# A change to a kernel

A Trainium2 kernel in raw Bass. Each change is traced through the code before it is run; then its result is given, and at the end why.

## The inputs

From the reference program:

~~~python
kernel_name = 'mk_xattn_ffn_d2_seqx_r4_c004b9'
~~~

The reference program's inputs, by name, type and shape:

~~~text
x: float32 [16, 256, 256]
ctx_1024: float32 [16, 77, 256]
L0_xattn_ln1_g: float32 [256]
L0_xattn_ln1_b: float32 [256]
L0_xattn_ln2_g: float32 [256]
L0_xattn_ln2_b: float32 [256]
L0_xattn_Wq: float32 [256, 1024]
L0_xattn_Wkv: float32 [256, 2048]
L0_xattn_Wo: float32 [1024, 256]
L0_ffn_W1: float32 [8, 256, 1024]
L0_ffn_b1: float32 [8, 1024]
L0_ffn_W2: float32 [8, 1024, 256]
L0_ffn_b2: float32 [8, 256]
L0_ffn_Wr: float32 [256, 8]
L0_ffn_br: float32 [8]
L0_ffn_gamma: float32 [256]
L0_ffn_beta: float32 [256]
L1_xattn_wq: float32 [256, 256]
L1_xattn_bq: float32 [256]
L1_xattn_wk: float32 [256, 256]
L1_xattn_bk: float32 [256]
L1_xattn_wv: float32 [256, 256]
L1_xattn_bv: float32 [256]
L1_xattn_wo: float32 [256, 256]
L1_xattn_bo: float32 [256]
L1_ffn_w1: float32 [1024, 256]
L1_ffn_conv_w: float32 [1024, 1, 3]
L1_ffn_conv_b: float32 [1024]
L1_ffn_w2: float32 [256, 1024]
~~~

## The kernel

This version passes the check below. Parts that the changes do not touch are left out, as marked.

~~~python
from contextlib import ExitStack
import concourse.bass as bass
from concourse import mybir
F32 = mybir.dt.float32
BF16 = mybir.dt.bfloat16
U32 = mybir.dt.uint32
ALU = mybir.AluOpType
ACT = mybir.ActivationFunctionType
AX = mybir.AxisListType
P = 128
B, S, D = 16, 256, 256
C = 77
DC = D // P
TT = S // P
H0, DH0 = 16, 64
INNER = H0 * DH0
PAIRS = H0 // 2
UNITS = H0 * TT
KEYS = S + C
KT = 3
KP = KEYS // KT
E, F, TOPK = 8, 1024, 2
FT = F // P
H1, DH1 = 16, 16
HT = D // P
HH = H1 // HT
EPS = 1e-5
# ... lines 28 to 35 stand in the diff
BANK_S, BANK_PT, BANK_PV, BANK_PJ = (0, 1), 2, 3, 4
HIGH_VALUES_AT = (2, 6, 10)
# ... lines 38 to 50 left out
        self.sem, self.per = sem, per
    def at(self, b, n):
        return b * self.per + n
def first(b):
    return isinstance(b, int) and b == 0
def turns(eng, turn):
    turn(0, front=True, chain=False, tail=False, ahead=True)
    turn(1, front=True, chain=True, tail=False, ahead=True)
    with eng.Fori(2, B - 1) as b:
        turn(b, front=True, chain=True, tail=True, ahead=True)
    turn(B - 1, front=True, chain=True, tail=True, ahead=False)
    turn(B, front=False, chain=True, tail=True, ahead=False)
    turn(B + 1, front=False, chain=False, tail=True, ahead=False)
def build(nc, x, ctx_in, ln1_g, ln1_b, ln2_g, ln2_b, Wq, Wkv, Wo, W1, b1, W2, b2, Wr, br, gamma, beta,
          wq, bq, wk, bk, wv, bv, wo, bo, fw1, conv_w, conv_b, fw2, out):
    assert KT * KP == KEYS and KP <= P
    with ExitStack() as stack:
# ... lines 68 to 71 left out
        def signal(name, per):
            return Signal(sem(name), per)
        wq0 = sb("wq0", [P, DC, INNER])
        wkv0 = sb("wkv0", [P, DC, 2 * INNER])
        wo0 = sb("wo0", [P, PAIRS, D])
# ... lines 77 to 84 left out
        wvT = sb("wvT", [P, DC, D]); woT = sb("woT", [P, DC, D])
        f1T = sb("f1T", [P, DC, F], BF16)
        f2T = sb("f2T", [P, FT, D], BF16)
        cw = sb("cw", [P, FT, 3]); cb = sb("cb", [P, FT])
# ... lines 89 to 106 left out
        aT = sb("aT", [P, PAIRS, S])
# ... lines 108 to 112 left out
        x1 = sb("x1", [P, TT, D]); y1 = sb("y1", [P, TT, D]); yT = sb("yT", [P, DC, S])
# ... lines 114 to 116 left out
        k1 = sb("k1", [P, HT, C])
        k1d = sb("k1d", [P, HT, HH, C])
        v1 = sb("v1", [C, H1, DH1 + 1])
# ... lines 120 to 129 left out
        hb = sb("hb", [P, FT, S + 2])
# ... lines 131 to 134 left out
        cv = hT[:, 0, :, :]
# ... lines 136 to 141 left out
        stb2 = hT[:, 1, :, :].rearrange("p a n -> p (a n)").bitcast(BF16)[:, 0:FT * D]
        ps = stack.enter_context(nc.psum_tensor("ps", [P, 8, 512], F32))
        psb = ps[:, :, :].rearrange("p a n -> p (a n)").bitcast(BF16).rearrange("p (a n) -> p a n", a=8)
        ld = {n: sem(f"ld_{n}") for n in ("vec", "w0", "l1", "ffn", "bias")}
# ... lines 146 to 152 left out
        kvT_ready = signal("kvT_ready", 1); cT_ready = signal("cT_ready", 1); k1d_ready = signal("k1d_ready", 1)
        v_done = signal("v_done", 2 * KT); v_ready = signal("v_ready", 2 * KT)
        q_done = signal("q_done", PAIRS); q_ready = signal("q_ready", PAIRS)
        k_done = signal("k_done", PAIRS); k_ready = signal("k_ready", PAIRS)
        score_done = signal("score_done", UNITS); max_ready = signal("max_ready", UNITS)
        exp_ready = signal("exp_ready", UNITS); pt_done = signal("pt_done", UNITS); pt_ready = signal("pt_ready", UNITS)
# ... lines 159 to 165 stand in the diff
        gap_ready = signal("gap_ready", 1); egap_ready = signal("egap_ready", 1)
        wtop_ready = signal("wtop_ready", 1); wB_done = signal("wB_done", 1); wB_ready = signal("wB_ready", 1)
# ... lines 168 to 173 left out
        moe_done = signal("moe_done", TOPK); b2_done = signal("b2_done", 1)
        var2_ready = signal("var2_ready", 3); rstd2_ready = signal("rstd2_ready", 3)
# ... lines 176 to 182 stand in the diff
        qx_ready = signal("qx_ready", 1); dg_ready = signal("dg_ready", 2)
        qxT_done = signal("qxT_done", 1); qxT_ready = signal("qxT_ready", 1)
        sB_done = signal("sB_done", 2); sB_ready = signal("sB_ready", 2)
        f1_done = signal("f1_done", 4); hb_ready = signal("hb_ready", 4); tap_ready = signal("tap_ready", 4)
        conv_ready = signal("conv_ready", 4); silu_ready = signal("silu_ready", 4)
# ... lines 188 to 196 left out
        def walk(b, front, chain, tail, ahead, slot, chain_part):
            for s in range(SLOTS):
                def part(s=s):
                    for c in range(PARTS):
# ... lines 201 to 204 left out
                slot(b, s, front, chain, ahead, part)
        @block.sync
        def _(sp):
# ... lines 208 to 211 left out
            with nc.allow_non_contiguous_dma(reason="small vectors laid out one feature per partition"):
# ... lines 213 to 221 left out
                sp.dma_start(wo0[:, :, :], Wo.rearrange("(j p) n -> p j n", p=P)).then_inc(ld["w0"], 16)
                sp.dma_start(wr[:, :, :], Wr.rearrange("(c p) n -> p c n", p=P)).then_inc(ld["w0"], 16)
                sp.dma_start(brow[:, :], row(br)).then_inc(ld["bias"], 16)
                sp.dma_start(cw[:, :, :], conv_w.rearrange("(j p) a k -> p j (a k)", p=P)).then_inc(ld["bias"], 16)
                sp.dma_start(cb[:, :], conv_b.rearrange("(j p) -> p j", p=P)).then_inc(ld["bias"], 16)
                for dst, src in ((gammaB, gamma), (betaB, beta), (boB, bo), (bvB, bv)):
                    sp.dma_start(dst[:, :], row(src).to_broadcast([P, D])).then_inc(ld["bias"], 16)
                for dst, src in ((bqp, bq), (bkp, bk)):
                    sp.dma_start(dst[:, :], src.rearrange("(t p) -> p t", p=P)).then_inc(ld["bias"], 16)
# ... lines 231 to 254 left out
        def _(pool):
# ... lines 256 to 265 left out
            pool.affine_select(out=own[:, :], in_=own[:, :], compare_op=ALU.is_ge, fill=0.0,
                               base=0, pattern=[[-DH1, HH]], channel_multiplier=1).then_inc(consts_made, 1)
            pool.wait_ge(consts_made, 4)
            pool.affine_select(out=own[:, :], in_=own[:, :], compare_op=ALU.is_ge, fill=0.0,
                               base=DH1 - 1, pattern=[[DH1, HH]], channel_multiplier=-1).then_inc(consts_made, 1)
            pool.memset(V[:, :, :, DH0:DH0 + 1], 1.0).then_inc(consts_made, 1)
            pool.memset(v1[:, :, DH1:DH1 + 1], 1.0).then_inc(consts_made, 1)
            pool.memset(hb[:, :, 0:1], 0.0).then_inc(consts_made, 1)
            pool.memset(hb[:, :, S + 1:S + 2], 0.0).then_inc(consts_made, 1)
            pool.memset(mv[:, :, :], 1.0).then_inc(consts_made, 1)
            pool.wait_ge(consts_made, CONSTS)
            pool.wait_ge(ld["bias"], 16 * 9)
# ... lines 278 to 284 left out
                pool.tensor_copy(kvT[:, :, :], kvTn[:, :, :]).then_inc(kvT_ready.sem, 1)
            def slot(b, s, front, chain, ahead, part):
# ... lines 287 to 293 stand in the diff
                    pool.tensor_copy(xres[:, :, :], xin[:, :, :]).then_inc(xres_ready.sem, 1)
                    pool.wait_ge(kvc_ready.sem, kvc_ready.at(b, 1))
                    pool.nop(nofuse=True)
                    pool.tensor_copy(cT[:, :, :], cTn[:, :, :]).then_inc(cT_ready.sem, 1)
                if ahead and s == NEXT_STATS_AT:
                    input_norm(b + 1)
                if ahead and s == NEXT_K_AT - 2:
                    pool.wait_ge(k_done.sem, k_done.at(b, PAIRS))
# ... lines 302 to 305 left out
                if chain and s == 1:
                    pool.wait_ge(k1v1_ready.sem, k1v1_ready.at(b - 1, 1))
                    for g in range(HT):
                        ins = pool.tensor_tensor(k1d[:, g, :, :], k1[:, g, :].unsqueeze(1).to_broadcast([P, HH, C]),
                                                 own[:, :].unsqueeze(2).to_broadcast([P, HH, C]), ALU.mult)
                    ins.then_inc(k1d_ready.sem, 1)
                part()
            def chain_part(b, c):
                if c == 0:
                    pool.wait_ge(y1_ready.sem, y1_ready.at(b, 1))
                    for t in range(TT):
                        ins = pool.tensor_tensor(x1[:, t, :], x1[:, t, :], betaB[:, :], ALU.add)
# ... lines 318 to 331 left out
        def _(pe):
            mm, tr = pe.matmul, pe.transpose
# ... lines 334 to 343 left out
            mm(ps[:, 7, 0:2], ones[:, :], absum[:, :], start=True, stop=True).then_inc(setup_pe, 1)
# ... lines 345 to 374 left out
            def transpose_latents(b):
                pe.wait_ge(xf_ready.sem, xf_ready.at(b, 1))
                transpose_tokens(ps, BANK_PJ, xf, ident).then_inc(xT_done.sem, 1)
# ... lines 378 to 382 left out
            def scores(b, u):
                p, t, h = u // 4, u // 2 % 2, u % 2
                pe.wait_ge(k_ready.sem, k_ready.at(b, p + 1))
                if u >= 2:
                    pe.wait_ge(exp_ready.sem, exp_ready.at(b, u - 1))
                r = slice(DH0 * h, DH0 * h + DH0)
                mm(ps[:, BANK_S[u % 2], 0:KEYS], qT[r, p % 2, t * P:(t + 1) * P], kT[r, p % 2, :],
                   start=True, stop=True).then_inc(score_done.sem, 1)
# ... lines 391 to 397 left out
            def attend(b, u):
                pe.wait_ge(pt_ready.sem, pt_ready.at(b, u + 1))
                if u:
                    pe.wait_ge(norm_ready.sem, norm_ready.at(b, u))
                for k in range(KT):
                    ins = mm(ps[:, BANK_PV, 0:DH0 + 1], PT[:, u % 2, k * P:(k + 1) * P], V[:, k, 2 * (u // 4) + u % 2, :],
                             start=k == 0, stop=k == KT - 1)
                ins.then_inc(pv_done.sem, 1)
            def transpose_a(b, p):
                pe.wait_ge(norm_ready.sem, norm_ready.at(b, 4 * p + 4))
# ... lines 408 to 419 stand in the diff
                if u >= 2:
                    pe.wait_ge(exp_ready.sem, exp_ready.at(b, u - 1))
                r = slice(DH0 * h, DH0 * h + DH0)
                mm(ps[:, BANK_S[u % 2], 0:KEYS], qT[r, p % 2, t * P:(t + 1) * P], kT[r, p % 2, :],
                   start=True, stop=True).then_inc(score_done.sem, 1)
# ... lines 425 to 431 left out
            def attend(b, u):
                pe.wait_ge(pt_ready.sem, pt_ready.at(b, u + 1))
                if u:
                    pe.wait_ge(norm_ready.sem, norm_ready.at(b, u))
                for k in range(KT):
                    ins = mm(ps[:, BANK_PV, 0:DH0 + 1], PT[:, u % 2, k * P:(k + 1) * P], V[:, k, 2 * (u // 4) + u % 2, :],
                             start=k == 0, stop=k == KT - 1)
                ins.then_inc(pv_done.sem, 1)
            def projections(b, u, front, chain, ahead):
                j, m = divmod(u, 4)
                if front and m == 0 and j + 1 < PAIRS:
# ... lines 443 to 455 left out
                if chain and u == Y1T_AT:
# ... lines 457 to 459 left out
                    transpose_tokens(ps, BANK_PJ, y1, ident).then_inc(y1T_done.sem, 1)
                if front and m == 3 and j:
                    if u < 15:
                        pe.wait_ge(v_ready.sem, v_ready.at(b, KT + j + 1))
                    elif not ahead:
                        pe.wait_ge(k_ready.sem, k_ready.at(b, min(j + 2, PAIRS)))
# ... lines 466 to 479 left out
                if u == NEXT_CT_AT:
                    pe.wait_ge(k_ready.sem, k_ready.at(b, j + 2))
                    pe.wait_ge(cT_ready.sem, cT_ready.at(b, 1))
# ... lines 483 to 495 left out
            def router(b, front_of):
# ... lines 497 to 499 left out
                for c in range(DC):
                    ins = mm(ps[0:1, BANK_PT, KT * P:KT * P + E], ysum[:, c:c + 1], wr[:, c, :], start=c == 0, stop=c == DC - 1)
                ins.then_inc(logit_done.sem, 1)
            def slot(b, s, front, chain, ahead, part):
# ... lines 504 to 512 stand in the diff
                        attend(b, u - 1)
                    if chain and s == LOGITS_AT:
# ... lines 515 to 518 left out
                        transpose_p(b, u)
                    projections(b, u, front, chain, ahead)
# ... lines 521 to 546 stand in the diff
                if n == 0:
                    pe.wait_ge(q1_ready.sem, q1_ready.at(b, 1))
                    pe.wait_ge(k1d_ready.sem, k1d_ready.at(b, 1))
                elif g:
                    pe.wait_ge(s1_shift.sem, s1_shift.at(b, n))
                else:
                    pe.wait_ge(a1_ready.sem, a1_ready.at(b, t))
                for m in range(2):
                    ins = mm(ps[:, ((5, 6), (7, 5))[g][m], 0:4 * C], q1T[:, g, t * P:(t + 1) * P],
# ... lines 556 to 563 stand in the diff
                    for h in range(4 * m, 4 * m + 4):
                        ins = tr(ps[0:C, (6, 7, 5, 6)[m], (h % 4) * P:(h % 4 + 1) * P], P1[:, h, :], ident[:, :])
                    ins.then_inc(t1_done.sem, 1)
            def layer1_attend(b, t):
                pe.wait_ge(t1_act.sem, t1_act.at(b, 2 * t + 2))
                pe.wait_ge(t1_dve.sem, t1_dve.at(b, 2 * t + 2))
                for h in range(H1):
                    ins = mm(ps[:, 7, h * (DH1 + 1):(h + 1) * (DH1 + 1)], PT1[:, h, :], v1[:, h, :], start=True, stop=True)
                ins.then_inc(pv1_done.sem, 1)
            def chain_part(b, c):
                if c == 0:
# ... lines 575 to 583 left out
                    mm(ps[:, 6, 0:2], ones[0:1, :], wtop[:, :], start=True, stop=True).then_inc(wB_done.sem, 1)
# ... lines 585 to 620 left out
                if c == 18:
                    pe.wait_ge(ynT_ready.sem, ynT_ready.at(b, 1))
                    for g in range(HT):
                        for d in range(DC):
                            ins = mm(ps[:, 7, g * S:(g + 1) * S], wqT[:, d, g * P:(g + 1) * P], yT[:, d, :],
                                     start=d == 0, stop=d == DC - 1)
                    ins.then_inc(q1_done.sem, 1)
                for t in range(TT):
                    if c in (19 + 5 * t, 20 + 5 * t):
                        layer1_scores(b, HT * t + c - 19 - 5 * t)
# ... lines 631 to 637 left out
                if c == 30:
                    pe.wait_ge(a1T_ready.sem, a1T_ready.at(b, 1))
                    for t in range(TT):
                        for d in range(DC):
                            ins = mm(ps[:, 6, t * D:(t + 1) * D], a1T[:, d, t * P:(t + 1) * P], woT[:, d, :],
                                     start=d == 0, stop=d == DC - 1)
                    ins.then_inc(wo1_done.sem, 1)
# ... lines 645 to 672 stand in the diff
                            ins = mm(ps[:, 5 + t, 0:D], q2[:, j, t * P:(t + 1) * P], f2T[:, j, :], start=j == 0, stop=j == FT - 1)
                        ins.then_inc(f2_done.sem, 1)
# ... lines 675 to 681 left out
                project_v(0, 0, k, kvTn)
            pe.wait_ge(v_ready.sem, v_ready.at(0, KT))
# ... lines 684 to 689 stand in the diff
            fn = act.activation
            act.wait_ge(setup_dve, SETUP_DVE_END)
            act.wait_ge(ld["vec"], 64)
            def q_out(b, p):
                act.wait_ge(q_done.sem, q_done.at(b, p + 1))
                fn(qT[:, p % 2, :], ps[:, BANK_PJ, 0:S], ACT.Copy, scale=DH0 ** -0.5).then_inc(q_ready.sem, 1)
            def v_out(b, n, k):
                act.wait_ge(v_done.sem, v_done.at(b, KT * n + k + 1))
                fn(V[:, k, 8 * n:8 * n + 8, 0:DH0], ps[0:KP, BANK_PJ, :].rearrange("p (h d) -> p h d", d=DH0), ACT.Copy)\
                    .then_inc(v_ready.sem, 1)
            def a_out(b, p):
                act.wait_ge(aT_done.sem, aT_done.at(b, p + 1))
                fn(aT[:, p, :], ps[:, BANK_PJ, 0:S], ACT.Copy).then_inc(aT_ready.sem, 1)
            def exps(b, u):
                act.wait_ge(max_ready.sem, max_ready.at(b, u + 1))
                fn(Pr[:, u % 2, :], ps[:, BANK_S[u % 2], 0:KEYS], ACT.Exp, bias=nmax[:, u % 2:u % 2 + 1])\
                    .then_inc(exp_ready.sem, 1)
            def latents_out(b):
                act.wait_ge(xT_done.sem, xT_done.at(b, 1))
                for c in range(DC):
                    ins = fn(kvTn[:, c, 0:S], ps[:, BANK_PJ, c * S:(c + 1) * S], ACT.Identity, scale=g2[:, c:c + 1], bias=bb2[:, c:c + 1])
                ins.then_inc(kvx_ready.sem, 1)
# ... lines 712 to 723 stand in the diff
                    fn(PT[:, u % 2, :], ps[0:KP, BANK_PT, 0:KT * P], ACT.Copy).then_inc(pt_ready.sem, 1)
                if chain and s == LOGITS_AT:
                    act.wait_ge(logit_done.sem, logit_done.at(b - 1, 1))
                    fn(lgr[:, :], ps[0:1, BANK_PT, KT * P:KT * P + E], ACT.Copy).then_inc(lgr_ready.sem, 1)
                if chain and s == LOGITS_AT + 1:
                    act.wait_ge(logit_ready.sem, logit_ready.at(b - 1, 1))
                    fn(ex[:, :], lg[:, :], ACT.Exp, bias=nlg[:, :], accum_out=exs[:, :]).then_inc(rexp_ready.sem, 1)
                if chain and s == LOGITS_AT + 2:
                    act.wait_ge(gap_ready.sem, gap_ready.at(b - 1, 1))
                    fn(egap[:, :], gap[:, :], ACT.Exp).then_inc(egap_ready.sem, 1)
                if front and m == 0 and j + 1 < PAIRS:
# ... lines 735 to 737 left out
                if chain and s == Y1T_AT:
                    act.wait_ge(y1T_done.sem, y1T_done.at(b - 1, 1))
                    for c in range(DC):
                        ins = fn(yT[:, c, :], ps[:, BANK_PJ, c * S:(c + 1) * S], ACT.Copy, accum_out=ysum[:, c:c + 1])
                    ins.then_inc(y1T_ready.sem, 1)
                if front and m == 3 and j and u < UNITS:
                    a_out(b, j - 1)
                if ahead and u == NEXT_XT_AT:
                    latents_out(b + 1)
                if ahead and u in NEXT_VALUES_AT:
                    v_out(b + 1, 0, j - 5)
                if ahead and u == NEXT_Q_AT:
                    q_out(b + 1, 0)
            def chain_part(b, c):
                if c == 0:
                    act.wait_ge(b1T_done.sem, b1T_done.at(b, 1))
                    fn(b1T[:, :], ps[:, 7, 0:TOPK * FT], ACT.Copy).then_inc(b1T_ready.sem, 1)
                if c in (2, 4, 6, 8):
                    for i in (c - 2, c - 1):
# ... lines 757 to 759 left out
                        for j in (2 * i, 2 * i + 1):
                            ins = fn(hT[:, j // FT, j % FT, :], ps[:, 5 + i % 3, (j % 2) * S:(j % 2 + 1) * S], ACT.Gelu,
                                     bias=b1T[:, j:j + 1])
                        ins.then_inc(gelu_ready.sem, 1)
                if c == 17:
                    act.wait_ge(ynT_done.sem, ynT_done.at(b, 1))
                    fn(flat(yT[:, :, :]), ps[:, 6, :], ACT.Copy).then_inc(ynT_ready.sem, 1)
                if c == 18:
                    act.wait_ge(q1_done.sem, q1_done.at(b, 1))
                    for g in range(HT):
# ... lines 770 to 778 stand in the diff
                        act.wait_ge(t1_done.sem, t1_done.at(b, 4 * t + m + 1))
                        fn(PT1[:, 4 * m:4 * m + 4, :].rearrange("p h q -> p (h q)"), ps[0:C, (6, 7, 5, 6)[m], :], ACT.Copy)\
                            .then_inc(t1_act.sem, 1)
                if c == 29:
                    act.wait_ge(a1T_done.sem, a1T_done.at(b, 1))
                    fn(flat(a1T[:, :, :]), ps[:, 5, :], ACT.Copy).then_inc(a1T_ready.sem, 1)
# ... lines 785 to 800 stand in the diff
                        fn(v, v, ACT.Silu).then_inc(silu_ready.sem, 1)
            latents_out(0)
            for k in range(KT):
# ... lines 804 to 809 stand in the diff
            tt, ts, stt, cp, red = (dve.tensor_tensor, dve.tensor_scalar, dve.scalar_tensor_tensor,
                                    dve.tensor_copy, dve.tensor_reduce)
# ... lines 812 to 817 left out
            for k, w in enumerate((stg1, stg2)):
                did(red(absum[:, k:k + 1], w, AX.X, ALU.add, apply_absolute_value=True))
            dve.wait_ge(setup_pe, 5)
            did(ts(mw[:, :], ps[:, 7, 0:2], 1.0 / (F * D), 1e-5, ALU.mult, ALU.max))
            did(dve.reciprocal(ws[:, :], mw[:, :]))
            for k, (w, dst) in enumerate(((stg1, stb1), (stg2, stb2))):
                did(ts(w, w, ws[:, k:k + 1], MAGIC, ALU.mult, ALU.add))
                did(ts(w, w, MAGIC, 1.0, ALU.subtract, ALU.min))
                did(ts(dst, w, -1.0, None, ALU.max))
# ... lines 827 to 829 left out
            for k, dst in enumerate((wqT, wkT, wvT, woT)):
# ... lines 831 to 833 left out
            dve.wait_ge(ld["bias"], 16 * 9)
# ... lines 835 to 852 left out
            def clink(b, ins):
                link(chain_link, b, ins)
# ... lines 855 to 868 left out
            def maxes(b, u):
                dve.wait_ge(score_done.sem, score_done.at(b, u + 1))
                red(nmax[:, u % 2:u % 2 + 1], ps[:, BANK_S[u % 2], 0:KEYS], AX.X, ALU.max, negate=True)\
                    .then_inc(max_ready.sem, 1)
            def k_out(b, p):
                dve.wait_ge(k_done.sem, k_done.at(b, p + 1))
                cp(kT[:, p % 2, :], ps[:, BANK_PJ, 0:KEYS]).then_inc(k_ready.sem, 1)
            def norm(b, u):
# ... lines 877 to 880 left out
                ts(aN[:, t, (2 * p + h) * DH0:(2 * p + h + 1) * DH0], ps[:, BANK_PV, 0:DH0], r, None, ALU.mult)\
                    .then_inc(norm_ready.sem, 1)
            def input_stats(b):
# ... lines 884 to 888 left out
                ts(var[:, 0:2], mv[:, 0:2, 1], 1.0 + EPS, EPS * EPS, ALU.mult, ALU.add).then_inc(xvar_ready.sem, 1)
            def input_norm(b):
                dve.wait_ge(xrstd_ready.sem, xrstd_ready.at(b, 1))
                normalise(xf, xin, mv, rstd)
                ts(cn[:, :], cin[:, :], mv[0:C, 2, 0:1], rstd[0:C, 2:3], ALU.subtract, ALU.mult).then_inc(xf_ready.sem, 1)
            def context_out(b):
# ... lines 895 to 897 left out
                cp(flat(cTn[:, :, :]), ps[:, BANK_PJ, 2 * C:4 * C]).then_inc(kvc_ready.sem, 1)
            def router(b, s):
                if s == 0:
                    dve.wait_ge(yrstd_ready.sem, yrstd_ready.at(b, 1))
                    normalise(y1, x1, mvy, rstdy).then_inc(y1_ready.sem, 1)
                if s == LOGITS_AT:
                    dve.wait_ge(lgr_ready.sem, lgr_ready.at(b, 1))
                    rlink(b, stt(lg[:, :], lgr[:, :], 1.0 / S, brow[:, :], ALU.mult, ALU.add))
                    red(nlg[:, :], lg[:, :], AX.X, ALU.max, negate=True).then_inc(logit_ready.sem, 1)
                if s == LOGITS_AT + 1:
                    dve.wait_ge(rexp_ready.sem, rexp_ready.at(b, 1))
                    rlink(b, dve.reciprocal(rex[:, :], exs[:, :]))
                    rlink(b, ts(rw[:, :], ex[:, :], rex[:, 0:1], None, ALU.mult))
# ... lines 911 to 914 left out
                    tt(gap[:, :], top[:, 1:2], top[:, 0:1], ALU.subtract).then_inc(gap_ready.sem, 1)
                if s == LOGITS_AT + 2:
                    dve.wait_ge(egap_ready.sem, egap_ready.at(b, 1))
                    rlink(b, ts(wden[:, :], egap[:, :], 1.0, None, ALU.add))
                    rlink(b, dve.reciprocal(wtop[:, 0:1], wden[:, :]))
                    tt(wtop[:, 1:2], egap[:, :], wtop[:, 0:1], ALU.mult).then_inc(wtop_ready.sem, 1)
                if s == LOGITS_AT + 3:
                    dve.wait_ge(wtop_ready.sem, wtop_ready.at(b, 1))
                    for k in range(TOPK):
                        ts(wrow[:, k, :], ones[0:1, :], wtop[:, k:k + 1], None, ALU.mult)
            def slot(b, s, front, chain, ahead, part):
                if s == 0:
# ... lines 927 to 933 stand in the diff
                        norm(b, u - 1)
                    if front and u % 4 == 1 and u // 4 + 1 < PAIRS:
# ... lines 936 to 938 left out
                    if ahead and s == NEXT_STATS_AT:
                        input_stats(b + 1)
                    if ahead and s == NEXT_NORM_AT:
                        input_norm(b + 1)
                    if ahead and s == NEXT_CT_AT:
                        context_out(b + 1)
                    if ahead and s == NEXT_K_AT:
                        k_out(b + 1, 0)
# ... lines 947 to 968 stand in the diff
                    links[chain_link] = 0
                if c == 0:
# ... lines 971 to 974 left out
                if c == 11:
# ... lines 976 to 978 left out
                    for t in range(TT):
                        ins = tt(y2[:, t, :], ps[:, 6, 0:D], y1[:, t, :], ALU.add)
                    clink(b, ins)
                if c in (12, 13):
# ... lines 983 to 985 left out
                    for t in range(TT):
                        ins = stt(y2[:, t, :], ps[:, (7, 5)[k], t * D:(t + 1) * D], wB[:, k:k + 1], y2[:, t, :], ALU.mult, ALU.add)
                    clink(b, ins)
                if c == 13:
                    stats(clink, b, tiles(y2), st2, mv2)
                    ts(var2[:, :], mv2[:, :, 1], EPS, None, ALU.add).then_inc(var2_ready.sem, 1)
# ... lines 992 to 1001 left out
                if c == 15:
                    stats(clink, b, tiles(x2), st2, mv2)
                    ts(var2[:, :], mv2[:, :, 1], EPS, None, ALU.add).then_inc(var2_ready.sem, 1)
# ... lines 1005 to 1007 left out
                for t in range(TT):
                    if c in (19 + 5 * t, 20 + 5 * t):
                        g = c - 19 - 5 * t
                        dve.wait_ge(s1_done.sem, s1_done.at(b, HT * t + g + 1))
# ... lines 1012 to 1019 left out
                        ins.then_inc(s1_shift.sem, 1)
# ... lines 1021 to 1025 left out
                    if c == 23 + 5 * t:
                        dve.wait_ge(pv1_done.sem, pv1_done.at(b, t + 1))
                        o = ps[:, 7, 0:H1 * (DH1 + 1)].rearrange("p (h d) -> p h d", h=H1)
                        clink(b, dve.reciprocal(rinv1[:, :], o[:, :, DH1]))
                        tt(a1[:, t, :].rearrange("p (h d) -> p h d", h=H1), o[:, :, 0:DH1],
                           rinv1[:, :].unsqueeze(2).to_broadcast([P, H1, DH1]), ALU.mult).then_inc(a1_ready.sem, 1)
                if c == 30:
                    dve.wait_ge(wo1_done.sem, wo1_done.at(b, 1))
                    dve.wait_ge(x2b_ready.sem, x2b_ready.at(b, 1))
                    clink(b, tt(x3[:, :, :], ps[:, 6, :].rearrange("p (t d) -> p t d", t=TT), x2[:, :, :], ALU.add))
                    stats(clink, b, tiles(x3), st2, mv2)
                    ts(var2[:, :], mv2[:, :, 1], EPS, None, ALU.add).then_inc(var2_ready.sem, 1)
                if c == 31:
                    dve.wait_ge(rstd2_ready.sem, rstd2_ready.at(b, 3))
                    clink(b, normalise(xn, x3, mv2, rstd2))
                    clink(b, red(am[:, :], xn[:, :, :], AX.X, ALU.max, apply_absolute_value=True))
                    clink(b, ts(am[:, :], am[:, :], 1e-5, 1.0 / 127.0, ALU.max, ALU.mult))
                    clink(b, dve.reciprocal(sc[:, :], am[:, :]))
                    for t in range(TT):
                        ins = ts(y2[:, t, :], xn[:, t, :], sc[:, t:t + 1], MAGIC, ALU.mult, ALU.add)
                    clink(b, ins)
                    ts(qx[:, :, :], y2[:, :, :], MAGIC, 127.0, ALU.subtract, ALU.min).then_inc(qx_ready.sem, 1)
                if c == 32:
# ... lines 1049 to 1074 stand in the diff
                    clink(b, dve.reciprocal(sc[:, :], am2[:, :]))
                    for t in range(TT):
# ... lines 1077 to 1089 stand in the diff
                    ins.then_inc(x4_ready.sem, 1)
            def turn(b, front, chain, tail, ahead):
                walk(b, front, chain, tail, ahead, slot, chain_part)
# ... lines 1093 to 1095 left out
            input_stats(0)
            input_norm(0)
# ... lines 1098 to 1103 stand in the diff
SETUP_DVE_END = SETUP_DVE_Q + 8 + 1 + 4
_INS = ['x', 'ctx_1024', 'L0_xattn_ln1_g', 'L0_xattn_ln1_b', 'L0_xattn_ln2_g', 'L0_xattn_ln2_b', 'L0_xattn_Wq',
# ... lines 1106 to 1108 left out
_OUTS = [((B, S, D), 'float32')]
# ... lines 1110 to 1126 left out
~~~

## The check

Each version is built for the chip and then run in the instruction-level simulator with its race detector on. The run must end, and the outputs must be finite and agree with the reference within bounds. A version can fail by a data race, a semaphore race, a deadlock, NaN or inf, wrong values, a read of memory that it has not written, or a refusal by the build. The simulator fills memory that was never written with NaN and refuses most reads of bytes that still belong to an earlier tile.

## Change 1, to the kernel above

~~~diff
--- before.py
+++ after.py
@@ -28,8 +28,8 @@
 MAGIC = 1.5 * 2.0 ** 23
 SLOTS = UNITS + 4
 CHAIN_AT = 10
-PARTS = 44
-PAIRED = (2, 4, 6, 8, 10, 12, 33, 42)
+PARTS = 46
+PAIRED = (1, 2, 4, 6, 8, 10, 11, 12, 33, 43)
 START = [CHAIN_AT + c - sum(c >= q for q in PAIRED) for c in range(PARTS)]
 assert START[-1] < SLOTS + CHAIN_AT
 TAIL = min(c for c in range(PARTS) if START[c] >= SLOTS)
@@ -159,7 +159,7 @@
         pv_done = signal("pv_done", UNITS); norm_ready = signal("norm_ready", UNITS)
         aT_done = signal("aT_done", PAIRS); aT_ready = signal("aT_ready", PAIRS)
         wo_done = signal("wo_done", TT); x1_ready = signal("x1_ready", TT)
-        k1_done = signal("k1_done", 1); v1_done = signal("v1_done", 1); k1v1_ready = signal("k1v1_ready", 1)
+        kv1_done = signal("kv1_done", 1); k1v1_ready = signal("k1v1_ready", 1)
         y1_ready = signal("y1_ready", 1); y1T_done = signal("y1T_done", 1); y1T_ready = signal("y1T_ready", 1)
         logit_done = signal("logit_done", 1); lgr_ready = signal("lgr_ready", 1); logit_ready = signal("logit_ready", 1)
         rexp_ready = signal("rexp_ready", 1); idx_ready = signal("idx_ready", 1)
@@ -176,7 +176,7 @@
         xn_ready = signal("xn_ready", 1); x2b_ready = signal("x2b_ready", 1)
         ynT_done = signal("ynT_done", 1); ynT_ready = signal("ynT_ready", 1)
         q1_done = signal("q1_done", 1); q1_ready = signal("q1_ready", 1)
-        s1_done = signal("s1_done", TT * HT); s1_shift = signal("s1_shift", TT * HT); e1_ready = signal("e1_ready", TT)
+        s1_done = signal("s1_done", TT * HT); s1_shift = signal("s1_shift", TT * HT); e1_ready = signal("e1_ready", TT * HT)
         t1_done = signal("t1_done", TT * 4); t1_act = signal("t1_act", TT * 2); t1_dve = signal("t1_dve", TT * 2)
         pv1_done = signal("pv1_done", TT); a1_ready = signal("a1_ready", TT)
         a1T_done = signal("a1T_done", 1); a1T_ready = signal("a1T_ready", 1); wo1_done = signal("wo1_done", 1)
@@ -287,7 +287,7 @@
                 if front and s == 0:
                     if chain:
                         pool.wait_ge(x1_ready.sem, x1_ready.at(b - 1, TT))
-                        pool.wait_ge(v1_done.sem, v1_done.at(b - 1, 1))
+                        pool.wait_ge(kv1_done.sem, kv1_done.at(b - 1, 1))
                         pool.nop(nofuse=True)
                     pool.wait_ge(xf_ready.sem, xf_ready.at(b, 1))
                     pool.nop(nofuse=True)
@@ -408,12 +408,11 @@
                 for t in range(TT):
                     ins = tr(ps[:, BANK_PJ, t * P:(t + 1) * P], aN[:, t, p * P:(p + 1) * P], ident[:, :])
                 ins.then_inc(aT_done.sem, 1)
-            def out_product(b, pairs):
-                for t in range(TT):
-                    for p in pairs:
-                        ins = mm(ps[:, t, 0:D], aT[:, p, t * P:(t + 1) * P], wo0[:, p, :], start=p == 0, stop=p == PAIRS - 1)
-                    if pairs[-1] == PAIRS - 1:
-                        ins.then_inc(wo_done.sem, 1)
+            def out_product(b, t, pairs):
+                for p in pairs:
+                    ins = mm(ps[:, 2 + t, 0:D], aT[:, p, t * P:(t + 1) * P], wo0[:, p, :], start=p == 0, stop=p == PAIRS - 1)
+                if pairs[-1] == PAIRS - 1:
+                    ins.then_inc(wo_done.sem, 1)
             def scores(b, u):
                 p, t, h = u // 4, u // 2 % 2, u % 2
                 pe.wait_ge(k_ready.sem, k_ready.at(b, p + 1))
@@ -504,9 +503,8 @@
                 u = s
                 if chain and s == 0:
                     pe.wait_ge(x1_ready.sem, x1_ready.at(b - 1, TT))
-                    pe.wait_ge(k1v1_ready.sem, k1v1_ready.at(b - 1, 1))
                 if u < UNITS:
-                    if front and u + 1 < UNITS:
+                    if front and 0 < u < UNITS - 1:
                         scores(b, u + 1)
                     part()
                     if front and u:
@@ -521,26 +519,28 @@
                     return
                 if front and s == UNITS:
                     attend(b, UNITS - 1)
+                if ahead and s < UNITS + 2:
+                    scores(b + 1, s - UNITS)
+                if front and s == UNITS:
                     pe.wait_ge(aT_ready.sem, aT_ready.at(b, PAIRS - 1))
-                    out_product(b, range(PAIRS - 1))
+                    out_product(b, 0, range(PAIRS - 1))
+                    pe.wait_ge(cT_ready.sem, cT_ready.at(b, 1))
+                    for g in range(HT):
+                        for c in range(DC):
+                            ins = mm(ps[:, BANK_PJ, g * C:(g + 1) * C], wkT[:, c, g * P:(g + 1) * P], cT[:, c, :],
+                                     start=c == 0, stop=c == DC - 1)
+                    for c in range(DC):
+                        ins = mm(ps[0:C, BANK_PJ, S:S + D], cT[:, c, :], wvT[:, c, :], start=c == 0, stop=c == DC - 1)
+                    ins.then_inc(kv1_done.sem, 1)
                 if front and s == UNITS + 1:
+                    pe.wait_ge(norm_ready.sem, norm_ready.at(b, UNITS))
+                    out_product(b, 1, range(PAIRS - 1))
+                    pe.wait_ge(k1v1_ready.sem, k1v1_ready.at(b, 1))
                     transpose_a(b, PAIRS - 1)
                 if front and s == UNITS + 2:
                     pe.wait_ge(aT_ready.sem, aT_ready.at(b, PAIRS))
-                    out_product(b, range(PAIRS - 1, PAIRS))
-                if front and s == UNITS + 3:
-                    pe.wait_ge(cT_ready.sem, cT_ready.at(b, 1))
-                    for g in range(HT):
-                        for c in range(DC):
-                            ins = mm(ps[:, 2, g * C:(g + 1) * C], wkT[:, c, g * P:(g + 1) * P], cT[:, c, :],
-                                     start=c == 0, stop=c == DC - 1)
-                    ins.then_inc(k1_done.sem, 1)
-                    for c in range(DC):
-                        ins = mm(ps[0:C, 3, 0:D], cT[:, c, :], wvT[:, c, :], start=c == 0, stop=c == DC - 1)
-                    ins.then_inc(v1_done.sem, 1)
-                    if ahead:
-                        pe.wait_ge(x1_ready.sem, x1_ready.at(b, 1))
-                        scores(b + 1, 0)
+                    for t in range(TT):
+                        out_product(b, t, range(PAIRS - 1, PAIRS))
                 part()
             def layer1_scores(b, n):
                 t, g = divmod(n, HT)
@@ -556,8 +556,7 @@
                              k1d[:, g, 4 * m:4 * m + 4, :].rearrange("p h c -> p (h c)"), start=True, stop=True)
                 ins.then_inc(s1_done.sem, 1)
             def layer1_transpose(b, t, ms):
-                if ms[0] == 0:
-                    pe.wait_ge(e1_ready.sem, e1_ready.at(b, t + 1))
+                pe.wait_ge(e1_ready.sem, e1_ready.at(b, HT * t + ms[0] // 2 + 1))
                 for m in ms:
                     if m == 3:
                         pe.wait_ge(t1_act.sem, t1_act.at(b, 2 * t + 1))
@@ -645,28 +644,28 @@
                 if c == 33:
                     pe.wait_ge(qx_ready.sem, qx_ready.at(b, 1))
                     transpose_tokens(psb, 5, qx, identb).then_inc(qxT_done.sem, 1)
-                if c in (33, 40):
+                if c in (33, 42):
                     pe.wait_ge(dg_ready.sem, dg_ready.at(b, 1 if c == 33 else 2))
                     for t in range(TT):
                         ins = mm(ps[:, 7, t * P:(t + 1) * P], ones[:, :], dg[:, t, :], start=True, stop=True)
                     ins.then_inc(sB_done.sem, 1)
-                if c in (34, 35):
-                    if c == 34:
+                if 34 <= c <= 37:
+                    n = c - 34
+                    if n == 0:
                         pe.wait_ge(qxT_ready.sem, qxT_ready.at(b, 1))
-                    for n in (2 * (c - 34), 2 * (c - 34) + 1):
-                        if n >= 2:
-                            pe.wait_ge(hb_ready.sem, hb_ready.at(b, n - 1))
-                        for j in (2 * n, 2 * n + 1):
-                            for d in range(DC):
-                                ins = mm(ps[:, (6, 5, 7, 6)[n], (j % 2) * S:(j % 2 + 1) * S], f1T[:, d, j * P:(j + 1) * P],
-                                         qxT[:, d, :], start=d == 0, stop=d == DC - 1)
-                        ins.then_inc(f1_done.sem, 1)
-                if c == 39:
+                    if n >= 2:
+                        pe.wait_ge(hb_ready.sem, hb_ready.at(b, n - 1))
+                    for j in (2 * n, 2 * n + 1):
+                        for d in range(DC):
+                            ins = mm(ps[:, (6, 5, 7, 6)[n], (j % 2) * S:(j % 2 + 1) * S], f1T[:, d, j * P:(j + 1) * P],
+                                     qxT[:, d, :], start=d == 0, stop=d == DC - 1)
+                    ins.then_inc(f1_done.sem, 1)
+                if c == 41:
                     pe.wait_ge(mj_ready.sem, mj_ready.at(b, 1))
                     for t in range(TT):
                         ins = tr(ps[:, 5, t * P:(t + 1) * P], mj[:, t * P:(t + 1) * P], ident[:, :])
                     ins.then_inc(mjT_done.sem, 1)
-                if c == 43:
+                if c == 45:
                     pe.wait_ge(q2_ready.sem, q2_ready.at(b, 4))
                     for t in range(TT):
                         for j in range(FT):
@@ -684,6 +683,7 @@
             project_q(0, 0, kvTn)
             project_k(0, 0, kvTn)
             scores(0, 0)
+            scores(0, 1)
             turns(pe, lambda b, front, chain, tail, ahead: walk(b, front, chain, tail, ahead, slot, chain_part))
         @block.scalar
         def _(act):
@@ -712,12 +712,12 @@
             def slot(b, s, front, chain, ahead, part):
                 u = s
                 j, m = divmod(u, 4)
-                if front and u + 1 < UNITS:
+                if front and 0 < u < UNITS - 1:
                     exps(b, u + 1)
+                if ahead and UNITS <= s < UNITS + 2:
+                    exps(b + 1, s - UNITS)
                 if front and s == UNITS + 1:
                     a_out(b, PAIRS - 1)
-                if ahead and s == UNITS + 3:
-                    exps(b + 1, 0)
                 part()
                 if front and u < UNITS:
                     act.wait_ge(pt_done.sem, pt_done.at(b, u + 1))
@@ -770,9 +770,10 @@
                         ins = fn(q1T[:, g, :], ps[:, 7, g * S:(g + 1) * S], ACT.Identity, scale=DH1 ** -0.5, bias=bqp[:, g:g + 1])
                     ins.then_inc(q1_ready.sem, 1)
                 for t in range(TT):
-                    if c == 20 + 5 * t:
-                        act.wait_ge(s1_shift.sem, s1_shift.at(b, HT * t + HT))
-                        v = P1[:, :, :].rearrange("p h c -> p (h c)")
+                    if c in (20 + 5 * t, 21 + 5 * t):
+                        g = c - 20 - 5 * t
+                        act.wait_ge(s1_shift.sem, s1_shift.at(b, HT * t + g + 1))
+                        v = P1[:, HH * g:HH * (g + 1), :].rearrange("p h c -> p (h c)")
                         fn(v, v, ACT.Exp).then_inc(e1_ready.sem, 1)
                     if c in (21 + 5 * t, 22 + 5 * t):
                         m = 2 * (c - 21 - 5 * t)
@@ -785,16 +786,16 @@
                 if c == 33:
                     act.wait_ge(qxT_done.sem, qxT_done.at(b, 1))
                     fn(flat(qxT[:, :, :]), psb[:, 5, 0:DC * S], ACT.Copy).then_inc(qxT_ready.sem, 1)
-                if c in (33, 40):
+                if c in (33, 42):
                     act.wait_ge(sB_done.sem, sB_done.at(b, 1 if c == 33 else 2))
                     fn(sB[:, :], ps[:, 7, 0:S], ACT.Copy).then_inc(sB_ready.sem, 1)
-                if c in (34, 35):
-                    for n in (2 * (c - 34), 2 * (c - 34) + 1):
-                        act.wait_ge(hb_ready.sem, hb_ready.at(b, n + 1))
-                        for j in (2 * n, 2 * n + 1):
-                            ins = fn(cv[:, j, :], hb[:, j, 1:S + 1], ACT.Identity, scale=cw[:, j, 1:2], bias=cb[:, j:j + 1])
-                        ins.then_inc(tap_ready.sem, 1)
-                if c == 37:
+                if 34 <= c <= 37:
+                    n = c - 34
+                    act.wait_ge(hb_ready.sem, hb_ready.at(b, n + 1))
+                    for j in (2 * n, 2 * n + 1):
+                        ins = fn(cv[:, j, :], hb[:, j, 1:S + 1], ACT.Identity, scale=cw[:, j, 1:2], bias=cb[:, j:j + 1])
+                    ins.then_inc(tap_ready.sem, 1)
+                if c == 39:
                     for n in range(4):
                         act.wait_ge(conv_ready.sem, conv_ready.at(b, n + 1))
                         v = flat(cv[:, 2 * n:2 * n + 2, :])
@@ -804,6 +805,7 @@
                 v_out(0, 0, k)
             q_out(0, 0)
             exps(0, 0)
+            exps(0, 1)
             turns(act, lambda b, front, chain, tail, ahead: walk(b, front, chain, tail, ahead, slot, chain_part))
         @block.vector
         def _(dve):
@@ -927,7 +929,7 @@
                     links[front_link] = links[router_link] = 0
                 u = s
                 if u < UNITS:
-                    if front and u + 1 < UNITS:
+                    if front and 0 < u < UNITS - 1:
                         maxes(b, u + 1)
                     part()
                     if front and u:
@@ -947,22 +949,22 @@
                     return
                 if front and s == UNITS:
                     norm(b, UNITS - 1)
+                if ahead and s < UNITS + 2:
+                    maxes(b + 1, s - UNITS)
+                if front and s == UNITS:
+                    dve.wait_ge(kv1_done.sem, kv1_done.at(b, 1))
+                    for g in range(HT):
+                        ts(k1[:, g, :], ps[:, BANK_PJ, g * C:(g + 1) * C], bkp[:, g:g + 1], None, ALU.add)
+                    tt(v1[:, :, 0:DH1], ps[0:C, BANK_PJ, S:S + D].rearrange("p (h d) -> p h d", h=H1),
+                       bvB[0:C, :].rearrange("p (h d) -> p h d", h=H1), ALU.add).then_inc(k1v1_ready.sem, 1)
                 if front and s == UNITS + 2:
                     for t in range(TT):
                         dve.wait_ge(wo_done.sem, wo_done.at(b, t + 1))
-                        tt(x1[:, t, :], ps[:, t, 0:D], xres[:, t, :], ALU.add).then_inc(x1_ready.sem, 1)
+                        tt(x1[:, t, :], ps[:, 2 + t, 0:D], xres[:, t, :], ALU.add).then_inc(x1_ready.sem, 1)
                 if front and s == UNITS + 3:
                     dve.wait_ge(x1_ready.sem, x1_ready.at(b, TT))
                     stats(flink, b, tiles(x1), sty, mvy)
                     ts(vary[:, :], mvy[:, :, 1], EPS, None, ALU.add).then_inc(yvar_ready.sem, 1)
-                    dve.wait_ge(k1_done.sem, k1_done.at(b, 1))
-                    for g in range(HT):
-                        ts(k1[:, g, :], ps[:, 2, g * C:(g + 1) * C], bkp[:, g:g + 1], None, ALU.add)
-                    dve.wait_ge(v1_done.sem, v1_done.at(b, 1))
-                    tt(v1[:, :, 0:DH1], ps[0:C, 3, 0:D].rearrange("p (h d) -> p h d", h=H1),
-                       bvB[0:C, :].rearrange("p (h d) -> p h d", h=H1), ALU.add).then_inc(k1v1_ready.sem, 1)
-                    if ahead:
-                        maxes(b + 1, 0)
                 part()
             def chain_part(b, c):
                 if c == 0:
@@ -1049,26 +1051,26 @@
                     for t in range(TT):
                         ins = ts(dg[:, t, :], ident[:, :], am[:, t:t + 1], mw[:, 0:1], ALU.mult, ALU.mult)
                     ins.then_inc(dg_ready.sem, 1)
-                if c in (34, 35):
+                if 34 <= c <= 37:
+                    n = c - 34
                     dve.wait_ge(sB_ready.sem, sB_ready.at(b, 1))
-                    for n in (2 * (c - 34), 2 * (c - 34) + 1):
-                        dve.wait_ge(f1_done.sem, f1_done.at(b, n + 1))
-                        tt(hb[:, 2 * n:2 * n + 2, 1:S + 1], ps[:, (6, 5, 7, 6)[n], :].rearrange("p (a q) -> p a q", a=2),
-                           sB[:, :].unsqueeze(1).to_broadcast([P, 2, S]), ALU.mult).then_inc(hb_ready.sem, 1)
-                if c in (35, 36):
-                    for n in (2 * (c - 35), 2 * (c - 35) + 1):
-                        dve.wait_ge(tap_ready.sem, tap_ready.at(b, n + 1))
-                        for j in (2 * n, 2 * n + 1):
-                            ins = stt(cv[:, j, :], hb[:, j, 0:S], cw[:, j, 0:1], cv[:, j, :], ALU.mult, ALU.add)
-                        clink(b, ins)
-                        for j in (2 * n, 2 * n + 1):
-                            ins = stt(cv[:, j, :], hb[:, j, 2:S + 2], cw[:, j, 2:3], cv[:, j, :], ALU.mult, ALU.add)
-                        ins.then_inc(conv_ready.sem, 1)
-                if c == 38:
+                    dve.wait_ge(f1_done.sem, f1_done.at(b, n + 1))
+                    tt(hb[:, 2 * n:2 * n + 2, 1:S + 1], ps[:, (6, 5, 7, 6)[n], :].rearrange("p (a q) -> p a q", a=2),
+                       sB[:, :].unsqueeze(1).to_broadcast([P, 2, S]), ALU.mult).then_inc(hb_ready.sem, 1)
+                if 35 <= c <= 38:
+                    n = c - 35
+                    dve.wait_ge(tap_ready.sem, tap_ready.at(b, n + 1))
+                    for j in (2 * n, 2 * n + 1):
+                        ins = stt(cv[:, j, :], hb[:, j, 0:S], cw[:, j, 0:1], cv[:, j, :], ALU.mult, ALU.add)
+                    clink(b, ins)
+                    for j in (2 * n, 2 * n + 1):
+                        ins = stt(cv[:, j, :], hb[:, j, 2:S + 2], cw[:, j, 2:3], cv[:, j, :], ALU.mult, ALU.add)
+                    ins.then_inc(conv_ready.sem, 1)
+                if c == 40:
                     dve.wait_ge(silu_ready.sem, silu_ready.at(b, 4))
                     red(mj[:, :], cv[:, :, :].rearrange("p j q -> p q j"), AX.X, ALU.max, apply_absolute_value=True)\
                         .then_inc(mj_ready.sem, 1)
-                if c == 39:
+                if c == 41:
                     dve.wait_ge(mjT_done.sem, mjT_done.at(b, 1))
                     clink(b, red(am2[:, :], ps[:, 5, 0:S].rearrange("p (t q) -> p t q", t=TT), AX.X, ALU.max))
                     clink(b, ts(am2[:, :], am2[:, :], 1e-5, 1.0 / 127.0, ALU.max, ALU.mult))
@@ -1077,13 +1079,13 @@
                         ins = ts(dg[:, t, :], ident[:, :], sc[:, t:t + 1], None, ALU.mult)
                     ins.then_inc(dg_ready.sem, 1)
                     ts(inv2[:, :], am2[:, :], mw[:, 1:2], None, ALU.mult)
-                if c in (41, 42):
+                if c in (43, 44):
                     dve.wait_ge(sB_ready.sem, sB_ready.at(b, 2))
-                    for n in (2 * (c - 41), 2 * (c - 41) + 1):
+                    for n in (2 * (c - 43), 2 * (c - 43) + 1):
                         v = cv[:, 2 * n:2 * n + 2, :]
                         clink(b, tt(v, v, sB[:, :].unsqueeze(1).to_broadcast([P, 2, S]), ALU.mult))
                         ts(q2[:, 2 * n:2 * n + 2, :], v, MAGIC, MAGIC, ALU.add, ALU.subtract).then_inc(q2_ready.sem, 1)
-                if c == 43:
+                if c == 45:
                     for t in range(TT):
                         dve.wait_ge(f2_done.sem, f2_done.at(b, t + 1))
                         ins = stt(x4[:, t, :], ps[:, 5 + t, 0:D], inv2[:, t:t + 1], x3[:, t, :], ALU.mult, ALU.add)
@@ -1098,6 +1100,7 @@
             context_out(0)
             k_out(0, 0)
             maxes(0, 0)
+            maxes(0, 1)
             turns(dve, turn)
 CONSTS = 10
 SETUP_DVE_Q = 10
~~~

### Trace

1. The diff, hunk by hunk.
   - Constants: PARTS 44→46, PAIRED gains 1, 11 and 43 and loses 42, so START and TAIL move.
   - Signals: k1_done and v1_done merge into kv1_done; e1_ready goes from TT to TT*HT per turn. Pool's wait is renamed.
   - out_product takes one t and uses bank 2+t instead of t.
   - PE slots: scores(b+1, 0/1) at s = 32, 33; the k1/v1 products move to s = 32 in bank 4 (BANK_PJ).
   - layer1_transpose waits e1_ready at HT*t + ms[0]//2 + 1.
   - FFN parts: f1, taps and conv spread over c = 34..38; silu 39, mj 40, transpose 41, second sB 42, q2 43–44, f2 45.
   - ACT: exps moved to match; the layer-1 Exp splits into halves at c = 20+5t and 21+5t.
   - DVE: maxes, k1/v1 evacuation and x1 banks moved to match. Prologue gains scores, maxes and exps (0, 1).

2. Schedule numbers. SLOTS = 36. START[c] = 10+c−(PAIRED entries ≤ c). START[19] = 10+19−8 = 21, START[20] = 22, START[21] = 23, START[28] = 30, START[33] = 34, START[34] = 35, START[35] = 36, START[45] = 45. The assertion 45 < 46 holds. TAIL becomes 35. Tail parts occupy slots 0..9, before part 0 at slot 10. The chain link count is unchanged: conv had two parts with two clinks each and now has four with one each.

3. Early scores: is bank 0 or 1 still being read when scores(b+1, 0) and (b+1, 1) write? At s = 32 PE first runs `attend(b, UNITS - 1)`, whose `pe.wait_ge(pt_ready.sem, pt_ready.at(b, u + 1))` needs count 32. ACT issues that copy after exps(b, 31), and ScalarE is strict FIFO; it also follows pt_done for unit 31, which needs that Exp's output. Those Exps had waited for max_ready. Both banks are free. The operands are covered by `k_ready.at(b, p + 1)` on the next batch.

4. nmax and Pr: can maxes(b+1, 0) overwrite a bias still in use? DVE's norm(b, 31) comes first and needs pv_done 32, which follows pt_ready 32. ACT rewrites Pr only after its own pt_done waits at slots 30 and 31. Both are ordered.

5. out_product in banks 2 and 3. Bank 2's last reader is the PT copy of unit 31, covered by pt_ready 32. Bank 3's last reader is norm(b, 31), covered by `pe.wait_ge(norm_ready.sem, norm_ready.at(b, UNITS))` at s = 33. The partial sums stay open until s = 34; the chain parts printed use banks 5, 6 and 7, and the next transpose_p is behind `x1_ready.at(b - 1, TT)` at slot 0. No other first_mm falls in those banks meanwhile.

6. k1/v1 in bank 4: columns 0..153 and 256..511 fit in 512. Each group finishes before the next start=True, which clears bits but not data. `aT_ready.at(b, PAIRS - 1)` frees the bank from a_out(b, 6). Before transpose_a(b, 7) reuses it, PE waits k1v1_ready. Old readers of k1 and v1: layer 1 waits k1d_ready at slot 21, and pv1 is consumed by c = 28, slot 30; PE issues both before kv1_done at 32, which DVE awaits. Closed.

7. Deadlock at s = 32, 33? DVE: norm(31), maxes(b+1, 0), wait kv1_done, inc k1v1_ready, then maxes(b+1, 1). PE: attend, scores, products, then at 33 scores before waiting k1v1_ready. ACT: exps(b+1, 1) before a_out(b, 7), each fed by the earlier step. The order has no cycle.

8. Layer 1 Exp, t = 0. PE c = 19: scores g = 0 into banks 5, 6. PE c = 20: waits s1_shift 1, then scores g = 1, by `((5, 6), (7, 5))[g][m]`, into banks 7 and 5. DVE c = 20: waits s1_done 2, processes those banks (body left out; its last instruction increments s1_shift to 2). ACT c = 20: waits s1_shift 1 only, Exp of heads 0..7, e1_ready = 1.

9. PE c = 21: the ACT counterpart copies m = 0 at c = 21 and m = 2 at c = 22, which matches ms starting at 0 and then 2; the call lines are left out. With ms[0] = 0 the wait is e1_ready ≥ 1. Then m = 0 is transposed into bank 6 and m = 1 into bank 7, by `(6, 7, 5, 6)[m]`. Question: has DVE finished with bank 7, which holds the g = 1 scores? The old wait, e1_ready t+1, followed an Exp that waited s1_shift HT*t + HT = 2, so DVE had finished. The new wait only proves s1_shift 1, the g = 0 half in banks 5 and 6.

10. Does some other PE wait between c = 20 (slot 22) and c = 21 (slot 23) reach past DVE's g = 1 work? In slot 22, attend(b, 21) waits norm_ready 21, which is norm(b, 20) in DVE slot 21. In slot 23, scores(b, 24) waits exp_ready 23, that is Exp 22, from maxes(22) in DVE slot 21; k_ready 7 is k_out(b, 6), also DVE slot 21. All precede DVE's part at slot 22. In turn B, with front False, even those vanish. layer1_transpose's other wait, on t1_act, applies only to m = 3.

11. So ACT's first-half Exp and DVE's g = 1 read of bank 7 run side by side, and PE may write bank 7 meanwhile. The Trainium skill's PSUM page says a TensorE write against a VectorE read in one bank and quadrant is a collision that the hardware does not arbitrate. The same happens at t = 1: e1_ready 3 against s1_shift 4.

12. For m = 2 and 3, e1_ready 2t+2 implies s1_shift 2t+2, so DVE has finished with the scores in banks 5 and 6 there. Only m = 1 in bank 7 lost its cover.

13. FFN parts: f1 n = 2, 3 wait hb_ready 1, 2 for banks 7, 6; n = 3's bank 6 was read by hb n = 0. DVE's hb n = 0 follows sB_ready, so bank 7 is free of ACT's sB read. Conv n at c = 35+n waits tap n+1. These hold.

14. Weighing: slots, banks 0–4 and the FFN respread are closed. Bank 7 in the layer-1 transpose is left with nothing between DVE's read and PE's overwrite, beginning in turn 1. The forecast is a data race reported on PSUM bank 7; a hidden wait at the call site is the remaining doubt.

Verdict before the run: it fails with a data race (chance of passing: 7 in 100).

### Result

The version failed with a data race.

~~~text
PsumBankConflict: PSUM bank conflict (core 0): PE WRITE(ps) and the earlier DVE READ(ps) both use PSUM bank 7, partitions 0-31, and nothing orders them: the earlier instruction is DVE instruction #296 and engine PE is only synchronized with DVE instructions through #295.
Prior Instruction I-5774 : DVE TensorReduce wait:S[s1_done]>=2 out=[dt.float32@nmax1_set:[[8, 128], [1, 4]]] in=[dt.float32@ps_set+3584:[[4096, 128], [77, 4], [1, 77]]] op=AluOpType.max axis=AxisListType.X negate=True 
Current Instruction I-1656 :  PE Matmult out=[dt.float32@ps_set+3584:[[4096, 77], [1, 128]]] in=[dt.float32@ident_set:[[128, 128], [1, 128]], dt.float32@P1_set+308:[[1232, 128], [1, 77]]] start_tensor_calc=True stop_tensor_calc=True is_transpose=True tile_size=(128, 128) tile_position=(0, 0) 
~~~

## Trying a fix

Step 9 found this. DVE #296 is the g = 1 TensorReduce (`s1_done` >= 2) at `ps_set+3584`, bank 7; PE's transpose from `P1_set+308` is m = 1, head 4, synchronized only through #295. Before m = 1, PE needs `s1_shift` 2t + 2; m = 0 keeps its half-Exp start.

~~~diff
--- before.py
+++ after.py
@@ -559,4 +559,6 @@
                 pe.wait_ge(e1_ready.sem, e1_ready.at(b, HT * t + ms[0] // 2 + 1))
                 for m in ms:
+                    if m == 1:
+                        pe.wait_ge(s1_shift.sem, s1_shift.at(b, HT * t + HT))
                     if m == 3:
                         pe.wait_ge(t1_act.sem, t1_act.at(b, 2 * t + 1))
~~~

The wait puts DVE's whole g = 1 part before the write to bank 7, for both values of t. DVE reaches that increment after s1_done 2t + 2, which PE issued one part earlier, so no cycle appears. No count changes. The remaining risk is a second fault in the left-out call sites or in the moved parts and banks, which the first stop may have hidden; the printed waits make that unlikely. Chance of passing: 88 in 100.

The patched version passed the check.

The pass confirms that the m = 1 wait supplies the missing order, and that no second fault stood behind it in the check; the patched version was not run on a chip. It cures the fault. The split Exp and the early start of m = 0 stay, and only the start of m = 1 alongside DVE's g = 1 work is given up. Waiting for `HT * t + HT` before the loop would also order it, but would delay m = 0.

## Why change 1 failed

The deciding rule is the one on the Trainium skill's PSUM page: two engines on one bank and quadrant at once collide, and the hardware does not arbitrate. A chip would be harmed whenever the accesses overlap, and also when PE's write lands before DVE's read, since DVE would then read transposed values in place of scores (not run).

Before the change, the single Exp over all heads waited for both of DVE's halves, so its `e1_ready` increment carried that order on to PE for every transpose, m = 1 included.

The trace in hindsight. Step 9 decided it, by setting the new count of 1 beside bank 7 and asking what the old Exp's wait had proved. Step 12 rightly confined the loss to m = 1.

Steps 8 and 9 leaned on left-out lines: the body of DVE's g = 1 work and the calls of `layer1_transpose`. The failing run closes the doubt in step 14 about a hidden wait at the call site, because PE was found ordered only through the instruction before the reduce. The t = 1 repeat in step 11 was not reported on its own, since the first run stopped at an earlier conflict; the `HT * t + HT` in the patched version covers it as well.

To carry over. When one signal is split into per-half signals, list every PSUM bank the consumer writes after each half, and check that the new count, or another wait ahead of the write, still proves that the other engines have finished with each of those banks.
